# A change to a kernel

A Trainium2 kernel in raw Bass. Each change is traced through the code before it is run; then its result is given, and at the end why.

## The inputs

From the reference program:

~~~python
kernel_name = 'mk_flamingo_gated_d1_seqx_r4_0f1a32'
~~~

The reference program's inputs, by name, type and shape:

~~~text
x: float32 [2, 1024, 256]
ctx_1024: float32 [2, 77, 256]
g_xattn: float32 [1]
g_ffn: float32 [1]
L0_xattn_Wq: float32 [256, 256]
L0_xattn_bq: float32 [256]
L0_xattn_Wk: float32 [256, 256]
L0_xattn_bk: float32 [256]
L0_xattn_Wv: float32 [256, 256]
L0_xattn_bv: float32 [256]
L0_xattn_Wo: float32 [256, 256]
L0_xattn_bo: float32 [256]
L0_ffn_w_gate: float32 [704, 256]
L0_ffn_w_up: float32 [704, 256]
L0_ffn_w_down: float32 [256, 704]
~~~

## The kernel

This version passes the check below. Parts that the changes do not touch are left out, as marked.

~~~python
from contextlib import ExitStack
import numpy as np
import concourse.bass as bass
from concourse import mybir
F32 = mybir.dt.float32
F32R = mybir.dt.float32r
BF16 = mybir.dt.bfloat16
U16 = mybir.dt.uint16
ALU = mybir.AluOpType
ACT = mybir.ActivationFunctionType
AX = mybir.AxisListType
P = 128
B, L, D = 2, 1024, 256
S = 77
NH, HD = 16, 16
I = 704
BLK = 16
KC = D // P
TILES = B * L // P
HPC = P // HD
GH = 4
NG = NH // GH
GW = GH * S
SC = (NH * S + P - 1) // P
SLOTS = 3
VW = HD + 1
JW = 256
JS = [min(JW, I - j * JW) for j in range((I + JW - 1) // JW)]
NJ = len(JS)
HC = (I + P - 1) // P
XB, HB = D // BLK, I // BLK
EPS = 1e-5
C0 = 1.5 * 2.0 ** 22
BELOW_1 = 1.0 - 2.0 ** -24
XQ_AT = 7
FIRST_LOOP, TRIPS = 5, 4
def head_base(c):
    return min(c * P // S, NH - SLOTS)
def constants():
    ident = np.eye(P, dtype=np.float32)
    row = np.arange(P)
    kmask = (row[:, None] // HD == np.arange(HPC)[None, :]).astype(np.float32)
    vmask = np.zeros((P, SC, SLOTS, VW), np.float32)
    for c in range(SC):
        r = c * P + row
        for j in range(SLOTS):
            vmask[:, c, j, :] = ((r // S == head_base(c) + j) & (r < NH * S))[:, None]
    return ident, kmask, vmask.reshape(P, SC * SLOTS * VW)
def build(nc, x, ctx, g_x, g_f, Wq, bq, Wk, bk, Wv, bv, Wo, bo, Wg, Wu, Wd, ident_c, kmask_c, vmask_c, out):
    with ExitStack() as st:
        def sb(name, shape, dt=F32):
            return st.enter_context(nc.sbuf_tensor(name, shape, dt))
        def sem(name):
            return st.enter_context(nc.semaphore(name))
        X = sb("X", [P, TILES * D])
# ... lines 56 to 79 left out
        kTh = sb("kTh", [P, KC, B * S], F32R)
        kTl = sb("kTl", [P, KC, B * S])
        kh = sb("kh", [P, B, KC, HPC * S], F32R)
        kl = sb("kl", [P, B, KC, HPC * S], F32R)
        wgh = sb("wgh", [P, KC, 2 * I], F32R)
        wgl = sb("wgl", [P, KC, 2 * I], F32R)
        wdT = sb("wdT", [P, HC, D])
        PIECES = [("gu", 0, 4), ("gu", 4, 4), ("gu", 8, 3), ("dn", 0, 1), ("dn", 1, 1)]
        GU_PIECES = 3
        WMAX = 4 * D
        wraw = sb("wraw", [P, 2 * I * D // P + KC * I])
        wa = sb("wa", [P, 2, WMAX])
        wc = sb("wc", [P, 2, WMAX], BF16)
# ... lines 93 to 126 left out
        hm = sb("hm", [P, HB])
        hs = sb("hs", [P, 2, HB])
        hr = sb("hr", [P, 2, HB])
        ha = sb("ha", [P, 2, I])
        hc = sb("hc", [P, 2, I], BF16)
        hq = sb("hq", [P, 2, HC * P])
        hT = sb("hT", [P, 2, HC * P])
        psS = [st.enter_context(nc.psum_tensor(f"psS{b}", [P, 512], F32)) for b in range(2)]
        psG = [st.enter_context(nc.psum_tensor(f"psG{b}", [P, 512], F32)) for b in range(2)]
        psT = [st.enter_context(nc.psum_tensor(f"psT{b}", [P, 512], F32)) for b in range(2)]
        psO = [st.enter_context(nc.psum_tensor(f"psO{b}", [P, 512], F32)) for b in range(2)]
        X_PAIRS = [0, 1, 2, 4, TILES // 2]
        l_x = [sem(f"l_x{k}") for k in range(len(X_PAIRS) - 1)]
        (l_ctx, l_ident, l_wk, l_wq, l_wv, l_wo, l_vmask, l_bk, l_gates, l_bq, l_kmask, l_bv, l_bo, l_gate, l_up,
         l_down) = [sem(n) for n in ("l_ctx", "l_ident", "l_wk", "l_wq", "l_wv", "l_wo", "l_vmask", "l_bk", "l_gates",
                                     "l_bq", "l_kmask", "l_bv", "l_bo", "l_gate", "l_up", "l_down")]
        (s_fill, s_const, s_rows, s_cT, s_cTs, s_kT, s_kTs, s_ksp, s_kh, s_kl, s_v, s_vs, s_vr, s_vb, s_tg,
         s_gbo) = [sem(n) for n in ("s_fill", "s_const", "s_rows", "s_cT", "s_cTs", "s_kT", "s_kTs", "s_ksp", "s_kh",
                                    "s_kl", "s_v", "s_vs", "s_vr", "s_vb", "s_tg", "s_gbo")]
        (w_max, w_scale, w_inv, w_a, w_c, w_cb, w_t, w_r, w_q, w_T, w_hi, w_lo, w_dT, w_ds) = [
            sem(n) for n in ("w_max", "w_scale", "w_inv", "w_a", "w_c", "w_cb", "w_t", "w_r", "w_q", "w_T", "w_hi",
                             "w_lo", "w_dT", "w_ds")]
        (q_st, q_mv, q_ve, q_rstd, q_xn, q_xg, q_xnT, q_xnTs, q_q, q_hi, q_lo) = [
            sem(n) for n in ("q_st", "q_mv", "q_ve", "q_rstd", "q_xn", "q_xg", "q_xnT", "q_xnTs", "q_q", "q_hi", "q_lo")]
        s_sc, s_mx, s_ex = sem("s_sc"), sem("s_mx"), sem("s_ex")
        (b_pT, b_pTs, b_pv, b_rc, b_at, b_atT, b_atTs, b_wo, b_x1, b_st, b_mv, b_ve, b_rstd, b_xn, b_max,
         b_scale, b_inv, b_a, b_c, b_cb, b_t, b_r, b_q) = [
            sem(n) for n in ("b_pT", "b_pTs", "b_pv", "b_rc", "b_at", "b_atT", "b_atTs", "b_wo", "b_x1",
                             "b_st", "b_mv", "b_ve", "b_rstd", "b_xn", "b_max", "b_scale", "b_inv", "b_a", "b_c",
                             "b_cb", "b_t", "b_r", "b_q")]
        z_step, z_q, z_hT, z_hTs = [sem(n) for n in ("z_step", "z_q", "z_hT", "z_hTs")]
        c_xT, c_hi, c_lo, c_gu, c_th, c_t1, c_h = [sem(n) for n in ("c_xT", "c_hi", "c_lo", "c_gu", "c_th", "c_t1", "c_h")]
        (d_max, d_scale, d_inv, d_hr, d_a, d_c, d_cb, d_t, d_r, d_q, d_hT, d_hTs, d_dn, d_out, d_st) = [
            sem(n) for n in ("d_max", "d_scale", "d_inv", "d_hr", "d_a", "d_c", "d_cb", "d_t", "d_r", "d_q", "d_hT", "d_hTs",
                             "d_dn", "d_out", "d_st")]
        def live(n):
            return not isinstance(n, int) or 0 <= n < TILES
        def done(eng, s, per, n, k=None):
            if not isinstance(n, int) or n >= 0:
                eng.wait_ge(s, per * n + (per if k is None else k))
        def done_apart(eng, s, per, n):
            done(eng, s, per, n)
            eng.memset(scratch[:, :], 0.0)
        def free(eng, *readers):
            for s, per, n, k in readers:
                if live(n):
                    return done(eng, s, per, n, k)
        def just(i, k):
            return isinstance(i, int) and i == k
        def Xt(n):
            return X[:, n * D:(n + 1) * D] if isinstance(n, int) else X[:, bass.ds(n * D, D)]
        def blocks(ap):
            return ap.rearrange("p (b k) -> p b k", k=BLK)
        def per_block(ap, nb):
            return ap.unsqueeze(2).to_broadcast([P, nb, BLK])
        def run(eng, iteration):
            for i in range(-1, FIRST_LOOP):
                iteration(i, i % 2)
            with eng.Fori(0, TRIPS) as t:
                iteration(2 * t + FIRST_LOOP, FIRST_LOOP % 2)
                iteration(2 * t + FIRST_LOOP + 1, (FIRST_LOOP + 1) % 2)
            for i in range(FIRST_LOOP + 2 * TRIPS, TILES + 4):
                iteration(i, i % 2)
        def wpiece(k):
            kind, a, m = PIECES[k]
            at = a * D if kind == "gu" else 2 * I * D // P + a * I
            w = m * (D if kind == "gu" else I)
            return at, w, w // BLK
        W_BANKS = [(k, lo, min(lo + 4 * P, 2 * I)) for lo in range(0, 2 * I, 4 * P) for k in range(KC)]
        def w_parts(lo, hi):
            cuts = []
            for up in range(2):
                for j in range(NJ):
                    r = up * I + j * JW
                    cuts.append((r, r + JS[j], 2 * JW * j + up * JS[j]))
            return [(max(a, lo), min(e, hi), to + max(a, lo) - a) for a, e, to in cuts if max(a, lo) < min(e, hi)]
        NC = I // P
        R = I - NC * P
        gv = wraw[:, 0:2 * I * D // P].rearrange("p (c d) -> p c d", d=D)
        LAST = TILES - 1
        PARTS = [(0, 2 * JW, range(2 * JW // P)), (2 * JW, I, range(2 * JW // P, HC))]
        block = st.enter_context(nc.Block())
        @block.sync
        def _(sp):
# ... lines 211 to 214 left out
            def load_x(k):
                a, e = X_PAIRS[k:k + 2]
                for b in range(B):
                    sp.dma_start(Xv[:, a:e, b], xv[:, a:e, b]).then_inc(l_x[k], 16)
# ... lines 219 to 235 left out
            def iteration(i, par):
                n, b = i - 4, par
                if live(n):
                    done(sp, d_out, 1, n)
                    if isinstance(n, int):
                        dst = ov[:, n // 2, b, :]
                    else:
                        dst = ov[:, bass.ds(n // 2, 1), b, :].rearrange("p t d -> p (t d)")
                    sp.dma_start(dst, Xt(n)).then_inc(d_st, 16)
            run(sp, iteration)
            sp.wait_ge(d_st, 16 * TILES)
        @block.scalar
        def _(act):
# ... lines 249 to 257 left out
            def values_out(b):
                act.wait_ge(s_v, B)
                act.activation(vs[:, b], psO[1][0:S, b * D:(b + 1) * D], ACT.Copy).then_inc(s_vs, 1)
            def keys(b):
                act.wait_ge(s_ksp, 1)
                act.wait_ge(l_kmask, 16)
                for hd in range(HPC):
                    ins = act.activation(kh[:, b, :, hd * S:(hd + 1) * S], kTh[:, :, b * S:(b + 1) * S].bitcast(F32),
                                         ACT.Copy, scale=kmask[:, hd:hd + 1])
                ins.then_inc(s_kh, 1)
            def weights_c(k):
                at, w, nb = wpiece(k)
                act.wait_ge(w_a, k + 1)
                if k >= 2:
                    act.wait_ge(w_r, k - 1)
                act.activation(wc[:, k % 2, 0:w], wa[:, k % 2, 0:w], ACT.Copy, scale=2.0 ** 22).then_inc(w_c, 1)
            def weights_hi(t):
                k, lo, hi = W_BANKS[t]
                act.wait_ge(w_T, t + 1)
                for r0, r1, to in w_parts(lo, hi):
                    ins = act.activation(wgh[:, k, to:to + r1 - r0], psG[t % 2][:, r0 - lo:r1 - lo], ACT.Copy)
                ins.then_inc(w_hi, 1)
            def weights_down(t):
                act.wait_ge(w_dT, t + 1)
                full = min(2, I // P - 2 * t)
                ins = act.activation(wdT[:, 2 * t:2 * t + full, :].rearrange("p c n -> p (c n)"),
                                     psG[t % 2][:, 0:full * D], ACT.Copy)
                if full < 2:
                    ins = act.activation(wdT[0:I % P, 2 * t + 1, :], psG[t % 2][0:I % P, D:2 * D], ACT.Copy)
                ins.then_inc(w_ds, 1)
            def exps(n, p, g):
                done(act, s_mx, NG, n, g + 1)
                if g == 0:
                    done(act, b_pT, 3, n - 2)
                for k in range(GH):
                    hd = g * GH + k
                    ins = act.activation(probs[:, p, hd * S:(hd + 1) * S], psS[g % 2][:, k * S:(k + 1) * S],
                                         ACT.Exp, bias=negmax[:, p, hd:hd + 1])
                ins.then_inc(s_ex, 1)
            def tanh(n, p, j):
                done(act, c_gu, NJ, n, j + 1)
                act.activation(th[:, (p + j) % 2, 0:JS[j]], psG[(p + j) % 2][:, 0:JS[j]], ACT.Tanh,
                               scale=0.5).then_inc(c_th, 1)
            def iteration(i, par):
                pq, ps, pb, pc, pd = [(par + k) % 2 for k in (1, 0, 1, 0, 1)]
                if live(i + 1):
                    n = i + 1
                    done(act, q_xnT, 1, n)
                    done(act, q_q, 1, n - 2)
                    act.activation(xnT[:, pq], psT[1][:, 0:KC * P], ACT.Copy).then_inc(q_xnTs, 1)
                if live(i - 1):
                    n = i - 1
                    done(act, b_pT, 3, n, 2)
                    act.activation(pT[:, pb, 4 * P:8 * P], psT[0][:, :], ACT.Copy).then_inc(b_pTs, 1)
                    done(act, b_pT, 3, n, 3)
                    act.activation(pT[:, pb, 8 * P:], psT[1][:, 0:2 * P], ACT.Copy).then_inc(b_pTs, 1)
                if live(i):
                    exps(i, ps, 0)
# ... lines 316 to 326 left out
                if live(i - 3) and not just(i - 3, LAST):
                    n = i - 3
                    done(act, d_a, 1, n)
                    done(act, d_r, 1, n - 2)
                    act.activation(hc[:, pd], ha[:, pd], ACT.Copy, scale=2.0 ** 22).then_inc(d_c, 1)
                if just(i, 2):
                    for t in range(HC // 2):
                        weights_down(t)
                if live(i - 2):
# ... lines 336 to 338 left out
                    act.activation(xqh[:, pc].rearrange("p k t -> p (k t)"), psT[0][:, 0:KC * P],
                                   ACT.Copy).then_inc(c_hi, 1)
                if live(i):
                    exps(i, ps, 1)
# ... lines 343 to 351 left out
                if live(i - 1):
                    n = i - 1
                    done(act, b_atT, 1, n)
                    done(act, b_wo, 1, n - 2)
                    act.activation(attT[:, pb], psT[1][:, 0:KC * P], ACT.Copy).then_inc(b_atTs, 1)
                if live(i):
                    exps(i, ps, 2)
# ... lines 359 to 365 left out
                if live(i):
                    done(act, b_pT, 3, i, 1)
                    done(act, b_pv, 1, i - 2)
                    act.activation(pT[:, ps, 0:4 * P], psT[0][:, :], ACT.Copy).then_inc(b_pTs, 1)
                if live(i - 3) and not just(i - 3, LAST):
                    n = i - 3
                    done(act, d_hT, 2, n, 1)
                    done(act, d_dn, 1, n - 2)
                    act.activation(hT[:, pd, 4 * P:], psT[1][:, 0:2 * P], ACT.Copy).then_inc(d_hTs, 1)
                if live(i):
                    exps(i, ps, 3)
                if just(i, 0):
                    weights_hi(0)
                    weights_hi(1)
                if just(i, 1):
                    weights_c(4)
                if live(i - 3) and not just(i - 3, LAST):
                    n = i - 3
                    done(act, d_hT, 2, n, 2)
                    act.activation(hT[:, pd, 0:4 * P], psT[0][:, :], ACT.Copy).then_inc(d_hTs, 1)
                if live(i - 2):
                    tanh(i - 2, pc, 2)
                if just(i - 3, LAST):
                    for k, (lo, hi, chunks) in enumerate(PARTS):
                        act.wait_ge(z_hT, k + 1)
                        a, m = chunks[0] * P, len(chunks) * P
                        act.activation(hT[:, pd, a:a + m], psT[k][:, 0:m], ACT.Copy).then_inc(z_hTs, 1)
            act.wait_ge(l_bq, 16)
            run(act, iteration)
        @block.vector
        def _(dve):
            dve.memset(ones[:, :], 1.0).then_inc(s_fill, 1)
            dve.memset(probs[:, :, NH * S:], 0.0).then_inc(s_fill, 1)
            dve.memset(hq[:, :, I:], 0.0).then_inc(s_fill, 1)
            dve.memset(wdT[I % P:, HC - 1, :], 0.0).then_inc(s_fill, 1)
            dve.wait_ge(s_cT, 1)
            dve.tensor_copy(ctxT[:, :, :, :].rearrange("p k b s -> p (k b s)"),
                            psT[0][:, 0:KC * B * S]).then_inc(s_cTs, 1)
            dve.wait_ge(l_ident, 16)
            dve.tensor_copy(rows[:, :].rearrange("p (j s) -> p j s", s=S),
                            ident[0:S, 0:S].unsqueeze(1).to_broadcast([S, SLOTS, S])).then_inc(s_rows, 1)
            def keys(b):
                for k in range(KC):
                    ins = dve.tensor_tensor(kh[:, b, k].rearrange("p (h s) -> p h s", s=S),
                                            kTh[:, k, b * S:(b + 1) * S].bitcast(F32).unsqueeze(1).to_broadcast([P, HPC, S]),
                                            kmask[:, :].unsqueeze(2).to_broadcast([P, HPC, S]), ALU.mult)
                ins.then_inc(s_kh, 1)
            def values_mask(b):
                dve.wait_ge(s_vr, b + 1)
                dve.wait_ge(l_vmask, 32)
                v4 = vblk[:, b].rearrange("p c (h v) -> p c h v", v=VW)[:, :, :, 0:HD]
                dve.tensor_tensor(v4, psG[b][:, 0:SC * SLOTS * HD].rearrange("p (c h v) -> p c h v", h=SLOTS, v=HD),
                                  v4, ALU.mult).then_inc(s_vb, 1)
            def weights_scale(k):
# ... lines 420 to 427 left out
                dve.tensor_reduce(m, blocks(wraw[:, at:at + w]), AX.X, ALU.max,
                                  apply_absolute_value=True).then_inc(w_max, 1)
                dve.wait_ge(w_max, k + 1)
                if k >= 2:
                    dve.wait_ge(w_q, k - 1)
                dve.tensor_scalar(sc, m, 1.0 / 6.0, 1e-12, ALU.mult, ALU.max).then_inc(w_scale, 1)
                dve.wait_ge(w_scale, k + 1)
                dve.reciprocal(m, sc).then_inc(w_inv, 1)
                dve.wait_ge(w_inv, 2 * k + 1)
                if k >= 2:
                    dve.wait_ge(w_a, k - 1)
                dve.tensor_scalar(r, m, BELOW_1, None, ALU.mult).then_inc(w_inv, 1)
            def weights_bits(k):
                at, w, nb = wpiece(k)
                dve.wait_ge(w_c, k + 1)
                bits = wc[:, k % 2, 0:w].bitcast(U16)
                dve.tensor_scalar(bits, bits, 0x7F80, 0x0040, ALU.bitwise_and, ALU.bitwise_or).then_inc(w_cb, 1)
            def weights_add(k):
                at, w, nb = wpiece(k)
                dve.wait_ge(w_cb, k + 1)
                dve.scalar_tensor_tensor(out=wa[:, k % 2, 0:w], in0=wc[:, k % 2, 0:w], scalar=C0,
                                         in1=wa[:, k % 2, 0:w], op0=ALU.max, op1=ALU.add).then_inc(w_t, 1)
            def weights_sub(k):
                at, w, nb = wpiece(k)
                dve.wait_ge(w_t, k + 1)
                dve.scalar_tensor_tensor(out=wa[:, k % 2, 0:w], in0=wc[:, k % 2, 0:w], scalar=C0,
                                         in1=wa[:, k % 2, 0:w], op0=ALU.max, op1=ALU.subtract).then_inc(w_r, 1)
            def weights_round(k):
                weights_bits(k)
                weights_add(k)
                weights_sub(k)
            def weights_lo(t):
                k, lo, hi = W_BANKS[t]
                dve.wait_ge(w_hi, t + 1)
                for r0, r1, to in w_parts(lo, hi):
                    ins = dve.tensor_tensor(wgl[:, k, to:to + r1 - r0], psG[t % 2][:, r0 - lo:r1 - lo],
                                            wgh[:, k, to:to + r1 - r0].bitcast(F32), ALU.subtract)
                ins.then_inc(w_lo, 1)
            def norm_q_stats(n, p):
                for k in range(len(l_x)):
                    if isinstance(n, int) and n in (2 * X_PAIRS[k], FIRST_LOOP + 1):
                        dve.wait_ge(l_x[k], 32)
                dve.bn_stats(st1[:, p], Xt(n)).then_inc(q_st, 1)
            def norm_q_mean(n, p):
                done_apart(dve, q_st, 1, n)
                dve.bn_aggr(mv1[:, p], st1[:, p]).then_inc(q_mv, 1)
            def norm_q_apply(n, p):
                done(dve, q_rstd, 1, n)
                done(dve, q_xnT, 1, n - 2)
                dve.tensor_scalar(xn[:, p], Xt(n), mv1[:, p, 0:1], rstd1[:, p:p + 1], ALU.subtract,
                                  ALU.mult).then_inc(q_xn, 1)
            def maxima(n, p, g):
                done(dve, s_sc, NG, n, g + 1)
                dve.tensor_reduce(negmax[:, p, g * GH:(g + 1) * GH],
                                  psS[g % 2][:, 0:GW].rearrange("p (h s) -> p h s", s=S), AX.X, ALU.max,
                                  negate=True).then_inc(s_mx, 1)
            def gated(n, p, j):
                k, w = (p + j) % 2, JS[j]
                done(dve, c_th, NJ, n, j + 1)
                dve.scalar_tensor_tensor(out=tg1[:, k, 0:w], in0=th[:, k, 0:w], scalar=1.0, in1=psG[k][:, 0:w],
                                         op0=ALU.add, op1=ALU.mult).then_inc(c_t1, 1)
            def hidden(n, p, j):
                k, w = (p + j) % 2, JS[j]
                done(dve, c_t1, NJ, n, j + 1)
                if j == 0:
                    done(dve, d_a, 1, n - 2)
                dve.scalar_tensor_tensor(out=h[:, p, j * JW:j * JW + w], in0=psG[k][:, w:2 * w], scalar=0.5,
                                         in1=tg1[:, k, 0:w], op0=ALU.mult, op1=ALU.mult).then_inc(c_h, 1)
            def h_max(n, p, j):
                done(dve, c_h, NJ, n, j + 1)
                a, w = j * JW, JS[j]
                dve.tensor_reduce(hm[:, a // BLK:(a + w) // BLK], blocks(h[:, p, a:a + w]), AX.X, ALU.max,
                                  apply_absolute_value=True).then_inc(d_max, 1)
            def h_scale(n, p):
                done(dve, d_max, NJ, n)
                done(dve, d_q, 1, n - 2)
                dve.tensor_scalar(hs[:, p], hm[:, :], 1.0 / 6.0, 1e-12, ALU.mult, ALU.max).then_inc(d_scale, 1)
            def h_inv(n, p):
                done(dve, d_scale, 1, n)
                done(dve, d_a, 1, n - 2)
                dve.reciprocal(hr[:, p], hs[:, p]).then_inc(d_inv, 1)
            def h_bits(n, p):
                done(dve, d_c, 1, n)
                bits = hc[:, p].bitcast(U16)
                dve.tensor_scalar(bits, bits, 0x7F80, 0x0040, ALU.bitwise_and, ALU.bitwise_or).then_inc(d_cb, 1)
            def h_floor(n, p):
                done(dve, d_cb, 2, n, 1)
                dve.tensor_scalar(hc[:, p], hc[:, p], C0, None, ALU.max).then_inc(d_cb, 1)
            def h_add(n, p):
                done(dve, d_cb, 2, n, 2)
                dve.tensor_tensor(ha[:, p], hc[:, p], ha[:, p], ALU.add).then_inc(d_t, 1)
            def residual_out(n):
                done(dve, d_dn, 1, n)
                dve.scalar_tensor_tensor(out=Xt(n), in0=psO[1][:, 0:D], scalar=tg[:, 1:2], in1=Xt(n), op0=ALU.mult,
                                         op1=ALU.add).then_inc(d_out, 1)
            def last_part(k, p):
                lo, hi, _ = PARTS[k]
                b0, b1 = lo // BLK, hi // BLK
                nb = b1 - b0
                m, sc, r = hm[:, b0:b1], hs[:, p, b0:b1], hr[:, p, b0:b1]
                hv, a, c = h[:, p, lo:hi], ha[:, p, lo:hi], hc[:, p, lo:hi]
                bits = c.bitcast(U16)
                step = 8 * k
                done(dve, c_h, NJ, LAST, (2, 3)[k])
                if k == 0:
                    done(dve, d_q, 1, LAST - 2)
                    done(dve, d_scale, 1, LAST - 1)
                dve.tensor_reduce(m, blocks(hv), AX.X, ALU.max, apply_absolute_value=True).then_inc(z_step, 1)
                dve.wait_ge(z_step, step + 1)
                dve.tensor_scalar(sc, m, 1.0 / 6.0, 1e-12, ALU.mult, ALU.max).then_inc(z_step, 1)
                dve.wait_ge(z_step, step + 2)
                dve.reciprocal(r, sc).then_inc(z_step, 1)
                dve.wait_ge(z_step, step + 3)
                dve.scalar_tensor_tensor(out=blocks(a), in0=blocks(hv), scalar=BELOW_1, in1=per_block(r, nb),
                                         op0=ALU.mult, op1=ALU.mult).then_inc(z_step, 1)
                dve.wait_ge(z_step, step + 4)
                dve.tensor_scalar(c, a, 2.0 ** 22, None, ALU.mult).then_inc(z_step, 1)
                dve.wait_ge(z_step, step + 5)
                dve.tensor_scalar(bits, bits, 0x7F80, 0x0040, ALU.bitwise_and, ALU.bitwise_or).then_inc(z_step, 1)
                dve.wait_ge(z_step, step + 6)
                dve.scalar_tensor_tensor(out=a, in0=c, scalar=C0, in1=a, op0=ALU.max, op1=ALU.add).then_inc(z_step, 1)
                dve.wait_ge(z_step, step + 7)
                dve.scalar_tensor_tensor(out=a, in0=c, scalar=C0, in1=a, op0=ALU.max,
                                         op1=ALU.subtract).then_inc(z_step, 1)
                dve.wait_ge(z_step, step + 8)
                if k == 0:
                    done(dve, d_hT, 2, LAST - 2)
                dve.tensor_tensor(blocks(hq[:, p, lo:hi]), blocks(a), per_block(sc, nb),
                                  ALU.mult).then_inc(z_q, 1)
            def x1_sum(n, p):
                done(dve, b_wo, 1, n)
                done(dve, q_xg, 1, n)
                dve.scalar_tensor_tensor(out=Xt(n), in0=psO[0][:, 0:D], scalar=tg[:, 0:1], in1=Xt(n), op0=ALU.mult,
                                         op1=ALU.add).then_inc(b_x1, 1)
            def x1_stats(n, p):
                done_apart(dve, b_x1, 1, n)
                dve.bn_stats(st2[:, p], Xt(n)).then_inc(b_st, 1)
            def x1_mean(n, p):
                done_apart(dve, b_st, 1, n)
                dve.bn_aggr(mv2[:, p], st2[:, p]).then_inc(b_mv, 1)
            def x1_norm(n, p):
                done(dve, b_rstd, 1, n)
                dve.tensor_scalar(xn2[:, :], Xt(n), mv2[:, p, 0:1], rstd2[:, p:p + 1], ALU.subtract,
                                  ALU.mult).then_inc(b_xn, 1)
            def x_max(n):
                done(dve, b_xn, 1, n)
                dve.tensor_reduce(xm[:, :], blocks(xn2[:, :]), AX.X, ALU.max,
                                  apply_absolute_value=True).then_inc(b_max, 1)
            def x_scale(n):
                done(dve, b_max, 1, n)
                dve.tensor_scalar(xs[:, :], xm[:, :], 1.0 / 6.0, 1e-12, ALU.mult, ALU.max).then_inc(b_scale, 1)
            def x_inv(n):
                done(dve, b_scale, 1, n)
                dve.reciprocal(xr[:, :], xs[:, :]).then_inc(b_inv, 1)
            def x_a(n):
                done(dve, b_inv, 1, n)
                dve.scalar_tensor_tensor(out=blocks(xa[:, :]), in0=blocks(xn2[:, :]), scalar=BELOW_1,
                                         in1=per_block(xr[:, :], XB), op0=ALU.mult, op1=ALU.mult).then_inc(b_a, 1)
            def x_c(n):
                done(dve, b_a, 1, n)
                dve.tensor_scalar(xc[:, :], xa[:, :], 2.0 ** 22, None, ALU.mult).then_inc(b_c, 1)
            def x_bits(n):
                done(dve, b_c, 1, n)
                bits = xc[:, :].bitcast(U16)
                dve.tensor_scalar(bits, bits, 0x7F80, 0x0040, ALU.bitwise_and, ALU.bitwise_or).then_inc(b_cb, 1)
            def x_add(n):
                done(dve, b_cb, 1, n)
                dve.scalar_tensor_tensor(out=xa[:, :], in0=xc[:, :], scalar=C0, in1=xa[:, :], op0=ALU.max,
                                         op1=ALU.add).then_inc(b_t, 1)
            def x_sub(n):
                done(dve, b_t, 1, n)
                dve.scalar_tensor_tensor(out=xneg[:, :], in0=xc[:, :], scalar=C0, in1=xa[:, :], op0=ALU.max,
                                         op1=ALU.subtract).then_inc(b_r, 1)
            def x_quant(n, p):
                done(dve, b_r, 1, n)
                done(dve, c_xT, 1, n - 2)
                dve.tensor_tensor(blocks(xq[:, p]), blocks(xneg[:, :]), per_block(xs[:, :], XB),
                                  ALU.mult).then_inc(b_q, 1)
            def iteration(i, par):
# ... lines 607 to 641 left out
                if live(i + 1):
                    n = i + 1
                    done(dve, q_hi, KC, n)
                    for k in range(KC):
                        dve.scalar_tensor_tensor(out=ql[:, pq, k], in0=psO[0][:, k * P:(k + 1) * P],
                                                 scalar=bqc[:, k:k + 1], in1=qh[:, pq, k].bitcast(F32), op0=ALU.add,
                                                 op1=ALU.subtract).then_inc(q_lo, 1)
                if live(i - 3) and not just(i - 3, LAST):
                    h_bits(i - 3, pd)
                if live(i - 2):
                    n = i - 2
                    done(dve, c_hi, 1, n)
                    dve.tensor_tensor(xql[:, pc].rearrange("p k t -> p (k t)"), psT[0][:, 0:KC * P],
                                      xqh[:, pc].rearrange("p k t -> p (k t)").bitcast(F32),
                                      ALU.subtract).then_inc(c_lo, 1)
                if just(i, -1):
                    dve.wait_ge(s_tg, 1)
                    dve.wait_ge(l_bo, 16)
                    dve.tensor_scalar(gbo[:, :], bo_b[:, :], tg[:, 0:1], None, ALU.mult).then_inc(s_gbo, 1)
                    weights_scale(1)
                if just(i, 0):
                    weights_scale(2)
                if just(i, 1):
                    weights_lo(2)
                    weights_lo(3)
                if live(i - 3) and not just(i - 3, LAST):
                    h_floor(i - 3, pd)
                if live(i - 1):
                    n = i - 1
                    o = psO[1][:, 0:NH * VW].rearrange("p (h v) -> p h v", v=VW)
                    done(dve, b_pv, 1, n)
                    dve.reciprocal(rsum[:, pb], o[:, :, HD]).then_inc(b_rc, 1)
# ... lines 674 to 717 left out
                if live(i - 2) and not just(i - 2, LAST):
                    h_max(i - 2, pc, 1)
                if live(i - 1):
                    x1_norm(i - 1, pb)
                if just(i - 2, LAST):
                    last_part(0, pc)
                if live(i - 2):
                    gated(i - 2, pc, 2)
                if live(i - 1):
                    x_max(i - 1)
                if live(i - 2):
                    hidden(i - 2, pc, 2)
                if just(i - 2, LAST):
                    residual_out(LAST - 1)
                    last_part(1, pc)
                if live(i - 1):
                    x_scale(i - 1)
                if live(i - 2) and not just(i - 2, LAST):
                    h_max(i - 2, pc, 2)
                if live(i - 1):
                    x_inv(i - 1)
                if live(i - 2) and not just(i - 2, LAST):
# ... lines 740 to 758 left out
            dve.wait_ge(s_ksp, 1)
            dve.tensor_tensor(kTl[:, :, :], kT[:, :, :], kTh[:, :, :].bitcast(F32), ALU.subtract).then_inc(s_ksp, 1)
            dve.wait_ge(l_kmask, 16)
            keys(0)
# ... lines 763 to 766 left out
        def _(pool):
# ... lines 768 to 771 left out
            def rstd(s_in, s_ve, s_out, s_used, mv, ve, out_, n, p):
                done(pool, s_in, 1, n)
                pool.tensor_tensor(ve[:, p:p + 1], mv[:, p, 1:2], eps[:, :], ALU.add).then_inc(s_ve, 1)
                done(pool, s_ve, 1, n)
                done(pool, s_used, 1, n - 2)
                pool.tensor_tensor(out_[:, p:p + 1], ve[:, p:p + 1], mhalf[:, :], ALU.pow).then_inc(s_out, 1)
            def keys_lo(b):
                for k in range(KC):
                    ins = pool.tensor_tensor(kl[:, b, k].rearrange("p (h s) -> p h s", s=S),
                                             kTl[:, k, b * S:(b + 1) * S].unsqueeze(1).to_broadcast([P, HPC, S]),
                                             kmask[:, :].unsqueeze(2).to_broadcast([P, HPC, S]), ALU.mult)
                ins.then_inc(s_kl, 1)
            def weights_a(k):
                at, w, nb = wpiece(k)
                pool.wait_ge(w_inv, 2 * k + 2)
                if k >= 2:
                    pool.wait_ge(w_q, k - 1)
                pool.tensor_tensor(blocks(wa[:, k % 2, 0:w]), blocks(wraw[:, at:at + w]),
                                   per_block(wr[:, k % 2, 0:nb], nb), ALU.mult).then_inc(w_a, 1)
            def weights_q(k):
                at, w, nb = wpiece(k)
                pool.wait_ge(w_r, k + 1)
                pool.tensor_tensor(blocks(wraw[:, at:at + w]), blocks(wa[:, k % 2, 0:w]),
                                   per_block(ws[:, k % 2, 0:nb], nb), ALU.mult).then_inc(w_q, 1)
            def add_bias(n):
                done(pool, q_xn, 1, n)
                pool.tensor_tensor(Xt(n), Xt(n), gbo[:, :], ALU.add).then_inc(q_xg, 1)
# ... lines 799 to 846 left out
        def _(pe):
            def mm3(o, ah, al, bh, bl, first, last):
                pe.matmul(o, ah, bh, start=first, stop=False)
                pe.matmul(o, ah, bl, start=False, stop=False)
                return pe.matmul(o, al, bh, start=False, stop=last)
# ... lines 852 to 865 left out
            def values_in(b):
                o = psO[1][0:S, b * D:(b + 1) * D]
                for k in range(KC):
                    pe.matmul(o, ctxT[:, k, b], wv[:, k, :], start=(k == 0), stop=False)
                pe.matmul(o, ones[:, 0:S], bvr[:, :], start=False, stop=True).then_inc(s_v, 1)
            def values_rows(b):
                for c in range(SC):
                    hb, r = head_base(c) * HD, c * P % S
                    ins = pe.matmul(psG[b][:, c * SLOTS * HD:(c + 1) * SLOTS * HD], rows[:, r:r + P],
                                    vs[:, b, hb:hb + SLOTS * HD], start=True, stop=True)
                ins.then_inc(s_vr, 1)
            def weights_T(t):
                k, lo, hi = W_BANKS[t]
                pe.wait_ge(w_q, lo // (4 * P) + 1)
                if t >= 2:
                    pe.wait_ge(w_lo, t - 1)
                for r in range(lo, hi, P):
                    at = r // P * D + k * P
                    ins = pe.transpose(psG[t % 2][:, r - lo:r - lo + P], wraw[:, at:at + P], ident[:, :])
                ins.then_inc(w_T, 1)
            def weights_dT(t):
                pe.wait_ge(w_q, len(PIECES))
                if t < 2:
                    pe.wait_ge(w_lo, len(W_BANKS) - 1 + t)
                else:
                    pe.wait_ge(w_ds, t - 1)
                for c in range(2 * t, 2 * t + 2):
                    m = min(P, I - c * P)
                    for k in range(KC):
                        at = 2 * I * D // P + k * I + c * P
                        to = (c - 2 * t) * D + k * P
                        ins = pe.transpose(psG[t % 2][0:m, to:to + P], wraw[:, at:at + m], ident[:, :])
                ins.then_inc(w_dT, 1)
            def scores(n, p, g):
                if g == 0:
# ... lines 901 to 911 left out
            def gate_up(n, p, j):
                if j == 0:
                    done(pe, c_lo, 1, n)
                if j >= 2:
                    done(pe, c_h, NJ, n, j - 1)
                else:
                    done(pe, c_h, NJ, n - 1, j + 2)
                at, w = 2 * JW * j, 2 * JS[j]
                for k in range(KC):
                    ins = mm3(psG[(p + j) % 2][:, 0:w], xqh[:, p, k], xql[:, p, k], wgh[:, k, at:at + w],
                              wgl[:, k, at:at + w], k == 0, k == KC - 1)
                ins.then_inc(c_gu, 1)
            def values(n, p, c0, c1):
                for c in range(c0, c1):
                    at = head_base(c) * VW
                    ins = pe.matmul(psO[1][:, at:at + SLOTS * VW], pT[:, p, c * P:(c + 1) * P], vblk[:, p, c, :],
                                    start=(c == 0), stop=(c == SC - 1), skip_group_check=True)
                return ins
            DOWN = [*range(4, HC), *range(4)]
            def down(p, c, first, last):
                return pe.matmul(psO[1][:, 0:D], hT[:, p, c * P:(c + 1) * P], wdT[:, c, :], start=(c == first),
                                 stop=(c == last))
            def attention_out(n, p):
                if just(n, 0):
                    pe.wait_ge(l_wo, 16)
                done(pe, b_atTs, 1, n)
                free(pe, (q_lo, KC, n + 2, KC), (b_x1, 1, n - 1, 1))
                for k in range(KC):
                    ins = pe.matmul(psO[0][:, 0:D], attT[:, p, k * P:(k + 1) * P], wo[:, k, :], start=(k == 0),
                                    stop=(k == KC - 1))
                ins.then_inc(b_wo, 1)
            def turn(o, src, m):
                for k in range(m):
                    ins = pe.transpose(o[:, k * P:(k + 1) * P], src[:, k * P:(k + 1) * P], ident[:, :])
                return ins
            def iteration(i, par):
                pq, ps, pb, pc, pd = [(par + k) % 2 for k in (1, 0, 1, 0, 1)]
                if live(i + 1):
                    n = i + 1
                    done(pe, q_xn, 1, n)
                    free(pe, (d_hTs, 2, i - 4, 1), (b_atTs, 1, i - 2, 1), (q_xnTs, 1, i, 1))
                    turn(psT[1], xn[:, pq], KC).then_inc(q_xnT, 1)
                if live(i - 1):
                    done(pe, s_ex, NG, i - 1)
                    free(pe, (d_hTs, 2, i - 4, 2), (b_pTs, 3, i - 1, 1))
                    turn(psT[0], probs[:, pb, 4 * P:8 * P], 4).then_inc(b_pT, 1)
                if live(i):
                    scores(i, ps, 0)
                    scores(i, ps, 1)
                if live(i - 1):
                    free(pe, (q_xnTs, 1, i + 1, 1), (d_hTs, 2, i - 4, 1))
                    turn(psT[1], probs[:, pb, 8 * P:], 2).then_inc(b_pT, 1)
                if live(i + 1):
                    n = i + 1
# ... lines 966 to 969 left out
                            ins = pe.matmul(psO[0][:, m * P:(m + 1) * P], wq[:, k, m * P:(m + 1) * P],
                                            xnT[:, pq, k * P:(k + 1) * P], start=(k == 0), stop=(k == KC - 1))
                    ins.then_inc(q_q, 1)
                if just(i, -1):
                    pe.wait_ge(l_wv, 16)
                    pe.wait_ge(l_bv, 16)
                    pe.wait_ge(s_fill, 4)
                    for b in range(B):
                        values_in(b)
                if just(i, 0):
                    pe.wait_ge(s_rows, 1)
                    pe.wait_ge(s_vs, B)
                    values_rows(0)
# ... lines 983 to 992 left out
                if live(i - 2):
                    n = i - 2
                    done(pe, b_q, 1, n)
                    free(pe, (b_pTs, 3, i - 1, 2), (d_hTs, 2, i - 4, 2))
                    turn(psT[0], xq[:, pc], KC).then_inc(c_xT, 1)
                if live(i - 1):
                    values(i - 1, pb, XQ_AT, SC).then_inc(b_pv, 1)
                if just(i, 2):
                    pe.wait_ge(w_ds, HC // 2)
                if live(i):
                    scores(i, ps, 2)
# ... lines 1004 to 1007 left out
                if live(i - 1):
                    n = i - 1
                    done(pe, b_at, 1, n)
                    free(pe, (b_pTs, 3, n, 3))
                    turn(psT[1], att[:, pb], KC).then_inc(b_atT, 1)
                if just(i, TILES):
                    attention_out(i - 1, pb)
# ... lines 1015 to 1021 left out
                if live(i):
                    scores(i, ps, 3)
                    done(pe, s_ex, NG, i, 2)
                    free(pe, (c_lo, 1, i - 2, 1), (b_pTs, 3, i - 1, 2))
                    turn(psT[0], probs[:, ps], 4).then_inc(b_pT, 1)
                if just(i, 0):
                    pe.wait_ge(s_vb, B)
                    weights_T(0)
                    weights_T(1)
                if live(i - 3) and not just(i - 3, LAST):
                    n = i - 3
                    done(pe, d_q, 1, n)
                    free(pe, (b_atTs, 1, i - 1, 1), (d_hTs, 2, i - 4, 1))
                    turn(psT[1], hq[:, pd, 4 * P:], 2).then_inc(d_hT, 1)
                if live(i - 2):
                    gate_up(i - 2, pc, 2)
# ... lines 1038 to 1063 left out
_INS = ["x", "ctx_1024", "g_xattn", "g_ffn", "L0_xattn_Wq", "L0_xattn_bq", "L0_xattn_Wk", "L0_xattn_bk",
        "L0_xattn_Wv", "L0_xattn_bv", "L0_xattn_Wo", "L0_xattn_bo", "L0_ffn_w_gate", "L0_ffn_w_up", "L0_ffn_w_down"]
def kernel(**inputs):
# ... lines 1067 to 1072 left out
    for name, a in given:
        arrays[f"in_{name}"] = a
        args.append(nc.dram_tensor(f"in_{name}", a.shape, mybir.dt.from_np(a.dtype), kind="ExternalInput").ap())
    args.append(nc.dram_tensor("out_x", (B, L, D), F32, kind="ExternalOutput").ap())
# ... lines 1077 to 1079 left out
~~~

## The check

Each version is built for the chip and then run in the instruction-level simulator with its race detector on. The run must end, and the outputs must be finite and agree with the reference within bounds. A version can fail by a data race, a semaphore race, a deadlock, NaN or inf, wrong values, a read of memory that it has not written, or a refusal by the build. The simulator fills memory that was never written with NaN and refuses most reads of bytes that still belong to an earlier tile. The race detector takes semaphore waits and drains, with what follows from them, as order. Queue order serves between TensorE's matmuls and transposes, except in the row-tile case below; on another engine it does not order a compute instruction's write after an earlier compute instruction's read, whatever the distance. It also counts as data races, when nothing orders them, two engines on one PSUM bank and 32-partition quadrant, reads included; two matmuls from different row tiles of one tiling mode into one bank and quadrant; and two Pool instructions in which different Q7 cores both read or both write the same 16 partitions, the cores being counted from each operand's start partition. A wait on an engine's compute instruction covers its earlier compute instructions. Most reads of SBUF or PSUM bytes last written under another tensor's name are refused, padding included.

## Change 1, to the kernel above

~~~diff
--- before.py
+++ after.py
@@ -83,7 +83,8 @@
         kl = sb("kl", [P, B, KC, HPC * S], F32R)
         wgh = sb("wgh", [P, KC, 2 * I], F32R)
         wgl = sb("wgl", [P, KC, 2 * I], F32R)
-        wdT = sb("wdT", [P, HC, D])
+        wdh = sb("wdh", [P, HC, D], F32R)
+        wdl = sb("wdl", [P, HC, D], F32R)
         PIECES = [("gu", 0, 4), ("gu", 4, 4), ("gu", 8, 3), ("dn", 0, 1), ("dn", 1, 1)]
         GU_PIECES = 3
         WMAX = 4 * D
@@ -130,7 +131,8 @@
         ha = sb("ha", [P, 2, I])
         hc = sb("hc", [P, 2, I], BF16)
         hq = sb("hq", [P, 2, HC * P])
-        hT = sb("hT", [P, 2, HC * P])
+        hTh = sb("hTh", [P, 2, HC * P], F32R)
+        hTl = sb("hTl", [P, 2, HC * P], F32R)
         psS = [st.enter_context(nc.psum_tensor(f"psS{b}", [P, 512], F32)) for b in range(2)]
         psG = [st.enter_context(nc.psum_tensor(f"psG{b}", [P, 512], F32)) for b in range(2)]
         psT = [st.enter_context(nc.psum_tensor(f"psT{b}", [P, 512], F32)) for b in range(2)]
@@ -143,9 +145,9 @@
         (s_fill, s_const, s_rows, s_cT, s_cTs, s_kT, s_kTs, s_ksp, s_kh, s_kl, s_v, s_vs, s_vr, s_vb, s_tg,
          s_gbo) = [sem(n) for n in ("s_fill", "s_const", "s_rows", "s_cT", "s_cTs", "s_kT", "s_kTs", "s_ksp", "s_kh",
                                     "s_kl", "s_v", "s_vs", "s_vr", "s_vb", "s_tg", "s_gbo")]
-        (w_max, w_scale, w_inv, w_a, w_c, w_cb, w_t, w_r, w_q, w_T, w_hi, w_lo, w_dT, w_ds) = [
+        (w_max, w_scale, w_inv, w_a, w_c, w_cb, w_t, w_r, w_q, w_T, w_hi, w_lo, w_dT, w_dh, w_ds) = [
             sem(n) for n in ("w_max", "w_scale", "w_inv", "w_a", "w_c", "w_cb", "w_t", "w_r", "w_q", "w_T", "w_hi",
-                             "w_lo", "w_dT", "w_ds")]
+                             "w_lo", "w_dT", "w_dh", "w_ds")]
         (q_st, q_mv, q_ve, q_rstd, q_xn, q_xg, q_xnT, q_xnTs, q_q, q_hi, q_lo) = [
             sem(n) for n in ("q_st", "q_mv", "q_ve", "q_rstd", "q_xn", "q_xg", "q_xnT", "q_xnTs", "q_q", "q_hi", "q_lo")]
         s_sc, s_mx, s_ex = sem("s_sc"), sem("s_mx"), sem("s_ex")
@@ -154,10 +156,10 @@
             sem(n) for n in ("b_pT", "b_pTs", "b_pv", "b_rc", "b_at", "b_atT", "b_atTs", "b_wo", "b_x1",
                              "b_st", "b_mv", "b_ve", "b_rstd", "b_xn", "b_max", "b_scale", "b_inv", "b_a", "b_c",
                              "b_cb", "b_t", "b_r", "b_q")]
-        z_step, z_q, z_hT, z_hTs = [sem(n) for n in ("z_step", "z_q", "z_hT", "z_hTs")]
+        z_step, z_q, z_hT, z_hTh, z_hTs = [sem(n) for n in ("z_step", "z_q", "z_hT", "z_hTh", "z_hTs")]
         c_xT, c_hi, c_lo, c_gu, c_th, c_t1, c_h = [sem(n) for n in ("c_xT", "c_hi", "c_lo", "c_gu", "c_th", "c_t1", "c_h")]
-        (d_max, d_scale, d_inv, d_hr, d_a, d_c, d_cb, d_t, d_r, d_q, d_hT, d_hTs, d_dn, d_out, d_st) = [
-            sem(n) for n in ("d_max", "d_scale", "d_inv", "d_hr", "d_a", "d_c", "d_cb", "d_t", "d_r", "d_q", "d_hT", "d_hTs",
+        (d_max, d_scale, d_inv, d_hr, d_a, d_c, d_cb, d_t, d_r, d_q, d_hT, d_hTh, d_hTs, d_dn, d_out, d_st) = [
+            sem(n) for n in ("d_max", "d_scale", "d_inv", "d_hr", "d_a", "d_c", "d_cb", "d_t", "d_r", "d_q", "d_hT", "d_hTh", "d_hTs",
                              "d_dn", "d_out", "d_st")]
         def live(n):
             return not isinstance(n, int) or 0 <= n < TILES
@@ -280,11 +282,11 @@
             def weights_down(t):
                 act.wait_ge(w_dT, t + 1)
                 full = min(2, I // P - 2 * t)
-                ins = act.activation(wdT[:, 2 * t:2 * t + full, :].rearrange("p c n -> p (c n)"),
+                ins = act.activation(wdh[:, 2 * t:2 * t + full, :].rearrange("p c n -> p (c n)"),
                                      psG[t % 2][:, 0:full * D], ACT.Copy)
                 if full < 2:
-                    ins = act.activation(wdT[0:I % P, 2 * t + 1, :], psG[t % 2][0:I % P, D:2 * D], ACT.Copy)
-                ins.then_inc(w_ds, 1)
+                    ins = act.activation(wdh[0:I % P, 2 * t + 1, :], psG[t % 2][0:I % P, D:2 * D], ACT.Copy)
+                ins.then_inc(w_dh, 1)
             def exps(n, p, g):
                 done(act, s_mx, NG, n, g + 1)
                 if g == 0:
@@ -371,7 +373,7 @@
                     n = i - 3
                     done(act, d_hT, 2, n, 1)
                     done(act, d_dn, 1, n - 2)
-                    act.activation(hT[:, pd, 4 * P:], psT[1][:, 0:2 * P], ACT.Copy).then_inc(d_hTs, 1)
+                    act.activation(hTh[:, pd, 4 * P:], psT[1][:, 0:2 * P], ACT.Copy).then_inc(d_hTh, 1)
                 if live(i):
                     exps(i, ps, 3)
                 if just(i, 0):
@@ -382,14 +384,14 @@
                 if live(i - 3) and not just(i - 3, LAST):
                     n = i - 3
                     done(act, d_hT, 2, n, 2)
-                    act.activation(hT[:, pd, 0:4 * P], psT[0][:, :], ACT.Copy).then_inc(d_hTs, 1)
+                    act.activation(hTh[:, pd, 0:4 * P], psT[0][:, :], ACT.Copy).then_inc(d_hTh, 1)
                 if live(i - 2):
                     tanh(i - 2, pc, 2)
                 if just(i - 3, LAST):
                     for k, (lo, hi, chunks) in enumerate(PARTS):
                         act.wait_ge(z_hT, k + 1)
                         a, m = chunks[0] * P, len(chunks) * P
-                        act.activation(hT[:, pd, a:a + m], psT[k][:, 0:m], ACT.Copy).then_inc(z_hTs, 1)
+                        act.activation(hTh[:, pd, a:a + m], psT[k][:, 0:m], ACT.Copy).then_inc(z_hTh, 1)
             act.wait_ge(l_bq, 16)
             run(act, iteration)
         @block.vector
@@ -397,7 +399,8 @@
             dve.memset(ones[:, :], 1.0).then_inc(s_fill, 1)
             dve.memset(probs[:, :, NH * S:], 0.0).then_inc(s_fill, 1)
             dve.memset(hq[:, :, I:], 0.0).then_inc(s_fill, 1)
-            dve.memset(wdT[I % P:, HC - 1, :], 0.0).then_inc(s_fill, 1)
+            dve.memset(wdh[I % P:, HC - 1, :].bitcast(F32), 0.0).then_inc(s_fill, 1)
+            dve.memset(wdl[I % P:, HC - 1, :].bitcast(F32), 0.0).then_inc(s_fill, 1)
             dve.wait_ge(s_cT, 1)
             dve.tensor_copy(ctxT[:, :, :, :].rearrange("p k b s -> p (k b s)"),
                             psT[0][:, 0:KC * B * S]).then_inc(s_cTs, 1)
@@ -463,6 +466,30 @@
                     ins = dve.tensor_tensor(wgl[:, k, to:to + r1 - r0], psG[t % 2][:, r0 - lo:r1 - lo],
                                             wgh[:, k, to:to + r1 - r0].bitcast(F32), ALU.subtract)
                 ins.then_inc(w_lo, 1)
+            def weights_down_lo(t):
+                dve.wait_ge(w_dh, t + 1)
+                full = min(2, I // P - 2 * t)
+                ins = dve.tensor_tensor(wdl[:, 2 * t:2 * t + full, :].rearrange("p c n -> p (c n)"),
+                                        psG[t % 2][:, 0:full * D],
+                                        wdh[:, 2 * t:2 * t + full, :].rearrange("p c n -> p (c n)").bitcast(F32),
+                                        ALU.subtract)
+                if full < 2:
+                    ins = dve.tensor_tensor(wdl[0:I % P, 2 * t + 1, :], psG[t % 2][0:I % P, D:2 * D],
+                                            wdh[0:I % P, 2 * t + 1, :].bitcast(F32), ALU.subtract)
+                ins.then_inc(w_ds, 1)
+            def hidden_lo(n, p, k):
+                done(dve, d_hTh, 2, n, k + 1)
+                if k == 0:
+                    done(dve, d_dn, 1, n - 2)
+                a, m = (4 * P, 2 * P) if k == 0 else (0, 4 * P)
+                dve.tensor_tensor(hTl[:, p, a:a + m], psT[1 - k][:, 0:m], hTh[:, p, a:a + m].bitcast(F32),
+                                  ALU.subtract).then_inc(d_hTs, 1)
+            def last_lo(k, p):
+                chunks = PARTS[k][2]
+                a, m = chunks[0] * P, len(chunks) * P
+                dve.wait_ge(z_hTh, k + 1)
+                dve.tensor_tensor(hTl[:, p, a:a + m], psT[k][:, 0:m], hTh[:, p, a:a + m].bitcast(F32),
+                                  ALU.subtract).then_inc(z_hTs, 1)
             def norm_q_stats(n, p):
                 for k in range(len(l_x)):
                     if isinstance(n, int) and n in (2 * X_PAIRS[k], FIRST_LOOP + 1):
@@ -664,6 +691,9 @@
                 if just(i, 1):
                     weights_lo(2)
                     weights_lo(3)
+                if just(i, 2):
+                    for t in range(HC // 2):
+                        weights_down_lo(t)
                 if live(i - 3) and not just(i - 3, LAST):
                     h_floor(i - 3, pd)
                 if live(i - 1):
@@ -721,15 +751,21 @@
                     x1_norm(i - 1, pb)
                 if just(i - 2, LAST):
                     last_part(0, pc)
+                if live(i - 3) and not just(i - 3, LAST):
+                    hidden_lo(i - 3, pd, 0)
                 if live(i - 2):
                     gated(i - 2, pc, 2)
                 if live(i - 1):
                     x_max(i - 1)
                 if live(i - 2):
                     hidden(i - 2, pc, 2)
+                if live(i - 3) and not just(i - 3, LAST):
+                    hidden_lo(i - 3, pd, 1)
                 if just(i - 2, LAST):
+                    last_lo(0, pc)
                     residual_out(LAST - 1)
                     last_part(1, pc)
+                    last_lo(1, pc)
                 if live(i - 1):
                     x_scale(i - 1)
                 if live(i - 2) and not just(i - 2, LAST):
@@ -929,8 +965,9 @@
                 return ins
             DOWN = [*range(4, HC), *range(4)]
             def down(p, c, first, last):
-                return pe.matmul(psO[1][:, 0:D], hT[:, p, c * P:(c + 1) * P], wdT[:, c, :], start=(c == first),
-                                 stop=(c == last))
+                at = slice(c * P, (c + 1) * P)
+                return mm3(psO[1][:, 0:D], hTh[:, p, at], hTl[:, p, at], wdh[:, c, :], wdl[:, c, :], c == first,
+                           c == last)
             def attention_out(n, p):
                 if just(n, 0):
                     pe.wait_ge(l_wo, 16)
@@ -973,7 +1010,7 @@
                 if just(i, -1):
                     pe.wait_ge(l_wv, 16)
                     pe.wait_ge(l_bv, 16)
-                    pe.wait_ge(s_fill, 4)
+                    pe.wait_ge(s_fill, 5)
                     for b in range(B):
                         values_in(b)
                 if just(i, 0):
~~~

### Trace

1. The diff in order.
 - `wdT` (F32) becomes `wdh` and `wdl`, F32R `[P, HC, D]`.
 - `hT` becomes `hTh` and `hTl`, F32R `[P, 2, HC*P]`.
 - Semaphores `w_dh`, `z_hTh` and `d_hTh` are added.
 - ACT `weights_down` writes `wdh` from `psG` and now increments `w_dh`, no longer `w_ds`.
 - The ACT hidden copies write `hTh` from `psT[1]` and `psT[0]` and increment `d_hTh`. The last tile's increment `z_hTh`.
 - DVE has two tail memsets in place of one, and PE waits `s_fill` 5 in place of 4.
 - DVE gains `weights_down_lo` (increments `w_ds`), `hidden_lo` (`d_hTs`) and `last_lo` (`z_hTs`).
 - Call sites: `weights_down_lo` at i = 2 after the c_lo block and before `h_floor`; `hidden_lo` around `gated`/`hidden` of j = 2; `last_lo` at i = 17.
 - PE `down` becomes `mm3`, three matmuls per chunk.

2. Space. `wdl` adds 6·256·4 = 6144 bytes and `hTl` adds 2·768·4 = 6144, so 12288 bytes per partition. Several declarations are left out, so the total cannot be formed. Large printed buffers are `wraw` 16896, `X` 16384, `wgh`+`wgl` 22528, and `kh`+`kl` 19712. Nothing printed comes near the roughly 208 KiB usable.

3. Operand legality. Is each new DVE subtract legal? It has one PSUM input (`psG` or `psT`) and one SBUF input, bitcast to F32, with an F32R output in SBUF. The Trainium skill (PSUM page) allows VectorE at most one tensor input from PSUM. This is the form `weights_lo` uses for `wgl`. `mm3` gets F32R on both sides with N = 256 and output `psO[1][:, 0:D]`, 1 KiB, inside one bank. Closed.

4. Fill and counts. The memsets on `s_fill` are ones, probs, hq, wdh and wdl: five, matching `wait_ge(s_fill, 5)`. I % P = 64, so rows 64 to 127 of chunk 5 are zeroed in both halves. The memset runs through an F32 bitcast of the same tensor name. `weights_down(2)` and its low half write rows 0 to 63. With full = min(2, 5 − 4) = 1, chunk 4 is whole and chunk 5 takes 64 rows. Every byte of both has a writer.

5. Steady hidden path. At iteration i, ACT issues the `hTh` copy from `psT[1]`, `exps(i, ps, 3)`, the copy from `psT[0]`, then `tanh(i-2, pc, 2)`. DVE issues `hidden_lo(i-3, pd, 0)` just before `gated(i-2, pc, 2)`, which already waits for that tanh. So the wait on `d_hTh` 2n+1 adds no new demand on ACT. For n = 5, `hidden_lo` 0 waits 11 and `hidden_lo` 1 waits 12, and `d_hTs` also rises by two per tile. Do ACT and DVE meet in one bank? `hidden_lo` waits for the ACT copy of that same bank, and the PE frees on `d_hTs` now follow both readers. Overwriting `hTl` is held by `done(dve, d_dn, 1, n - 2)`. Closed for the printed lines.

6. Last tile, i = 17. DVE runs `last_part(0)`, `hidden_lo(14, pd, 0)`, `gated`, `hidden`, `hidden_lo(14, pd, 1)`, then `last_lo(0)`, which waits `z_hTh` 1. ACT supplies it at i = 18 after `z_hT` 1. `last_lo(0)` stands before `residual_out(14)`, so a PE wait on `d_out` 15 ahead of the first transpose would lock. Those PE lines are left out, so this stays open.

7. Down-weight path at i = 2, ACT side. HC = 6, so `for t in range(HC // 2)` gives t = 0, 1, 2, all issued before the `live(i - 2)` block that increments `c_hi`. ACT waits `w_dT` 1, then 2, then 3. Only after `weights_down(2)` can it reach `.then_inc(c_hi, 1)` for n = 0. At i = 2 that is the first `c_hi` increment, since n = i − 2 is negative earlier.

8. PE side. `weights_dT(0)` and `(1)` wait `w_lo` len(W_BANKS) − 1 + t. 2I = 1408 in steps of 512 gives three ranges times KC = 2, so six banks and waits of 5 and 6. Then `weights_dT(2)` executes `pe.wait_ge(w_ds, t - 1)`, which is `w_ds` ≥ 1. Where PE calls these is left out, but the function's own wait applies wherever the call stands, and its `.then_inc(w_dT, 1)` is what takes `w_dT` to 3.

9. Who raises `w_ds` now? Before the change ACT did, at the end of `weights_down(0)`, so it was 1 before ACT waited for `w_dT` 3. Now `weights_down(0)` raises `w_dh`, and `w_ds` comes only from DVE `weights_down_lo(0)`. Its call at `just(i, 2)` stands after the `live(i - 2)` block, whose first line for n = 0 is `done(dve, c_hi, 1, n)`: a wait for `c_hi` ≥ 1.

10. Can DVE pass that wait early? The only `c_hi` increment is ACT's, behind `weights_down(2)`. The chain is:
 - DVE waits `c_hi` 1 before `weights_down_lo(0)`.
 - ACT waits `w_dT` 3 before `c_hi`.
 - PE waits `w_ds` 1 before `w_dT` 3.
 - `w_ds` 1 needs DVE `weights_down_lo(0)`.
 Each engine takes its waits in program order, so no schedule breaks the cycle. Values stick at `w_dT` = 2, `w_dh` = 2, `w_ds` = 0, `c_hi` = 0.

11. Could a left-out line of DVE's `iteration` raise `w_ds` earlier? The diff adds exactly one call of `weights_down_lo`, and its hunk context places it after `weights_lo(3)`, behind the c_lo block. The old code raised `w_ds` in ACT's `weights_down` alone, as its counts of 1 and HC // 2 = 3 show. Nothing closes the cycle.

12. Weighing. The fills, operand rules and steady `psT` hand-over hold. The tail order in step 6 is only a possible second lock. The cycle of step 10 is met at iteration 2 on every schedule, before any down projection is computed. The forecast is a deadlock among ACT, DVE and PE, with ACT held in `weights_down(2)`.

Verdict before the run: it deadlocks (chance of passing: 2 in 100).

### Result

The version deadlocked.

~~~text
DeadlockException: Deadlock detected!
simulate(): machine quiescent with 38 timeline(s) still parked — deadlock:
  core 0 I-1053: parked on SemWait { wait: SyncWait { sync_type: semaphore, id: 194, ant_name: Some("c_hi"), wait_mode: sem_ge_imm, wait_value: Some(1), wait_reg: None }, receive_overhead_ns: 7 }
  core 0 I-2095: parked on SemWait { wait: SyncWait { sync_type: semaphore, id: 175, ant_name: Some("b_mv"), wait_mode: sem_ge_imm, wait_value: Some(2), wait_reg: None }, receive_overhead_ns: 35 }
[cut]
~~~

## Trying a fix

Step 10 found this cycle: the message's `c_hi` ≥ 1 is DVE's wait before `weights_down_lo(0)`; `b_mv` ≥ 2 is Pool's for tile 1, held behind it. The low halves must precede that wait. `last_lo(0)` has step 6's likely ordering slip, so it moves behind `residual_out` and `last_part(1)`.

~~~diff
--- before.py
+++ after.py
@@ -676,4 +676,7 @@
                 if live(i - 3) and not just(i - 3, LAST):
                     h_bits(i - 3, pd)
+                if just(i, 2):
+                    for t in range(HC // 2):
+                        weights_down_lo(t)
                 if live(i - 2):
                     n = i - 2
@@ -692,7 +695,4 @@
                     weights_lo(2)
                     weights_lo(3)
-                if just(i, 2):
-                    for t in range(HC // 2):
-                        weights_down_lo(t)
                 if live(i - 3) and not just(i - 3, LAST):
                     h_floor(i - 3, pd)
@@ -763,7 +763,7 @@
                     hidden_lo(i - 3, pd, 1)
                 if just(i - 2, LAST):
-                    last_lo(0, pc)
                     residual_out(LAST - 1)
                     last_part(1, pc)
+                    last_lo(0, pc)
                     last_lo(1, pc)
                 if live(i - 1):
~~~

ACT already had to pass all three `weights_down` calls before `c_hi` 1, so taking `w_dh` 1 to 3 just before that DVE wait asks nothing new of earlier work. DVE then raises `w_ds` 1, which frees PE's third transpose. At the tail, `d_out` 15 and `z_q` 2 come before any `z_hTh` wait. Counts and space do not change. The remaining risk is in the left-out PE tail and down-projection lines, which could hide a second fault. Chance of passing: 84 in 100.

The patched version passed the check.

The run confirms the forecast: the cycle is gone and no second fault shows (not run on a chip). The earlier `weights_down_lo` calls cure it and keep the whole change. Before the run it was said that the low halves must precede the `c_hi` wait; that is too strict. The cycle runs through `w_ds` ≥ 1 alone, so only `weights_down_lo(0)` has to precede it. PE's printed wait for `w_ds` 3 stands after the transposes that raise `c_xT`, so on the printed lines the other two calls could have stayed behind the `c_lo` block. Moving `last_lo(0, pc)` puts it behind `residual_out(LAST - 1)` and `last_part(1, pc)` on DVE, so `z_hTs` 1 now comes after `d_out` 15 and `z_q` 2. That hunk rested on a guess at left-out PE lines, so it is not proven needed. Giving `b_mv` to Pool's `rstd` rests on a left-out call.

## Why change 1 failed

The deciding rule comes from the code: each engine's waits stand in its own instruction stream, so an increment cannot come before a wait that precedes it there. Before the change `weights_down(0)` on ACT raised `w_ds` itself, and PE's wait needed nothing more from DVE. The Trainium skill (hang debugging) names an unsatisfiable set of semaphore waits as a cause of kernel hangs, so a chip would hang too (not run).

The trace in hindsight. The verdict before the run was right. Steps 8 to 10 decided it and hold. The stuck values in step 10 rest partly on left-out calls, and the message as printed does not show them; it confirms the wait on `c_hi` ≥ 1. Step 6 left open a second lock at i = 17. The patched version moves `last_lo(0, pc)` behind `residual_out(LAST - 1)` and `last_part(1, pc)`, so its pass does not tell whether the first order would have locked. The open space total of step 2 is settled, since the patched version builds with the same buffers.

To carry over. When a semaphore's increment moves from one engine to another, take every wait on it and check that the new incrementing instruction does not stand behind a wait which itself needs that wait's result. Here that meant following `w_ds` through PE's `w_dT` and ACT's `c_hi` back to DVE.
